# A change to a kernel

A Trainium2 kernel in raw Bass. Each change is traced through the code before it is run; then its result is given, and at the end why.

## The inputs

From the reference program:

~~~python
kernel_name = 'mk_seq_postln_d1_jaxref_r4_ce4fcf'
_drawn_inputs = setup_inputs
def setup_inputs(seed: int=0):
    np.random.seed(seed)
    _w = jnp.asarray
    def _L0_attn_setup():
        import jax, jax.numpy as jnp
        import numpy as np
        B, N, D = (2, 512, 256)
        H, FD, HD = (16, 16, 64)
        ENC = 128
        EPS = 1e-12
        RD = 4.0
        RRD = 2.0
        R2 = float(np.sqrt(2.0))
        def taylor_exp(x):
            x2 = (x[..., :, None] * x[..., None, :]).reshape(*x.shape[:-1], FD * FD) / R2
            return jnp.concatenate([jnp.ones_like(x[..., :1]), x / RRD, x2 / RD], axis=-1)
        key = jax.random.key(seed)
        ks = jax.random.split(key, 7)
        s = 1.0 / np.sqrt(D)
        x = jax.random.normal(ks[0], (B, N, D), dtype=jnp.float32)
        Wq = jax.random.normal(ks[1], (H * FD, D), dtype=jnp.float32) * s
        Wk = jax.random.normal(ks[2], (H * FD, D), dtype=jnp.float32) * s
        Wv = jax.random.normal(ks[3], (H * HD, D), dtype=jnp.float32) * s
        Wk_enc = jax.random.normal(ks[4], (H * FD, D), dtype=jnp.float32) * s
        Wv_enc = jax.random.normal(ks[5], (H * HD, D), dtype=jnp.float32) * s
        Wout = jax.random.normal(ks[6], (D, H * HD), dtype=jnp.float32) * s
        return {'x': x, 'Wq': Wq, 'Wk': Wk, 'Wv': Wv, 'Wk_enc': Wk_enc, 'Wv_enc': Wv_enc, 'Wout': Wout}
    _L0_attn_in = _L0_attn_setup()
    def _L0_ffn_setup():
        import jax, jax.numpy as jnp
        import numpy as np
        E, H, I = (8, 256, 1024)
        B, S = (4, 512)
        key = jax.random.key(seed)
        k0, k1, k2, k3 = jax.random.split(key, 4)
        s = 0.02
        return {'hidden_states': jax.random.normal(k0, (B, S, H), dtype=jnp.float32), 'w1': jax.random.normal(k1, (E, H, I), dtype=jnp.float32) * s, 'b1': jnp.zeros((E, I), dtype=jnp.float32), 'w2': jax.random.normal(k2, (E, I, H), dtype=jnp.float32) * s, 'b2': jnp.zeros((E, H), dtype=jnp.float32), 'wr': jax.random.normal(k3, (H, E), dtype=jnp.float32) * s, 'br': jnp.zeros((E,), dtype=jnp.float32)}
    _L0_ffn_in = _L0_ffn_setup()
    _d = {'L0_attn_x': _L0_attn_in['x'], 'L0_attn_Wq': _L0_attn_in['Wq'], 'L0_attn_Wk': _L0_attn_in['Wk'], 'L0_attn_Wv': _L0_attn_in['Wv'], 'L0_attn_Wk_enc': _L0_attn_in['Wk_enc'], 'L0_attn_Wv_enc': _L0_attn_in['Wv_enc'], 'L0_attn_Wout': _L0_attn_in['Wout'], 'L0_ffn_w1': _L0_ffn_in['w1'], 'L0_ffn_b1': _L0_ffn_in['b1'], 'L0_ffn_w2': _L0_ffn_in['w2'], 'L0_ffn_b2': _L0_ffn_in['b2'], 'L0_ffn_wr': _L0_ffn_in['wr'], 'L0_ffn_br': _L0_ffn_in['br']}
    _x0 = _d['L0_attn_x']
    _d['L0_attn_x'] = jax.random.normal(jax.random.fold_in(jax.random.key(seed), 1), (8, 512, 256), dtype=_x0.dtype)
    del _x0
    return _d
def setup_inputs(seed=0):
    import zlib
    import numpy as np
    out = dict(_drawn_inputs(seed))
    spreads = {'L0_ffn_b1': (0.0, 0.409), 'L0_ffn_b2': (0.0, 0.1), 'L0_ffn_br': (0.0, 0.1)}
    factors = {}
    for name, (base, spread) in spreads.items():
        noise = np.random.default_rng([zlib.crc32(name.encode()), seed]).standard_normal(out[name].shape)
        drawn = base * np.exp(spread * noise) if base else spread * noise
        out[name] = jnp.asarray(drawn.astype(out[name].dtype))
    for name, factor in factors.items():
        out[name] = (out[name] * factor).astype(out[name].dtype)
    return out
~~~

## The kernel

This version passes the check below. Parts that the changes do not touch are left out, as marked.

~~~python
from contextlib import ExitStack
import numpy as np
import concourse.bass as bass
from concourse import mybir
F32 = mybir.dt.float32
F32R = mybir.dt.float32r
BF16 = mybir.dt.bfloat16
I32 = mybir.dt.int32
ALU = mybir.AluOpType
ACT = mybir.ActivationFunctionType
AX = mybir.AxisListType
P = 128
B, N, D = 8, 512, 256
H, FD, HD = 16, 16, 64
NT = N // P
KD = D // P
PAIRS = H // 2
PM = 4
NK = N + P
E, I = 8, 1024
TOK = B * N
TT = TOK // P
IC = I // P
SLOTS = TT + E - 1
CQ = float(1.0 / (4.0 * np.sqrt(2.0)))
HALF_ROOT = float(np.sqrt(0.5))
EPS_Z, EPS_LN = 1e-12, 1e-5
SKIP = 2 * TOK
UNITS, GAPS, WIDTH = 4, 32, 1792
UNIT_BLOCKS = [[(NT, 0, 0)], [(0, 0, 0)], [(3, 384, 0), (1, 128, 128)], [(2, 256, 0)]]
UNIT_AT, UNIT_COLS = [0, 512, 1024, 1536], [512, 512, 512, 256]
FIXED, FIXES = [1, 3, 5, 7], 7
RING, ATT, INV = 4, 12, 4
V_LATE_AT = {0: 0, 2: 1, 4: 2, 5: 3, 6: 4}
QK_AT = {10: 0, 12: 1, 14: 2, 16: 3, 18: 4}
OUT_AT = {15: 0, 20: 1, 21: 2, 22: 3}
V_EARLY_AT = {23: 0, 24: 1, 25: 2, 26: 3, 27: 4}
TURN_AT, ROUTER_AT = {28: 0, 29: 1}, 30
XH_GAP, XL_GAP = 7, 8
INVERT_GAP, NORM_GAP, MOMENTS_GAP, CENTRE_GAP, RSTD_GAP = 1, 6, 24, 26, 25
COPY_UNIT, DEN_UNIT = 3, 2
QH = N // 2
def piece_numbers():
    order = []
    for b in range(B):
        for g in range(GAPS):
            if g in V_LATE_AT:
                order.append((b, "v", NT + 1 + V_LATE_AT[g]))
            if g in QK_AT and b + 1 < B:
                order.append((b + 1, "qk", QK_AT[g]))
            if g in OUT_AT and b > 0:
                order.append((b - 1, "out", OUT_AT[g]))
            if g in V_EARLY_AT and b + 1 < B:
                order.append((b + 1, "v", V_EARLY_AT[g]))
            if g in TURN_AT and b > 0:
                order.append((b - 1, "turn", TURN_AT[g]))
            if g == ROUTER_AT and b > 0:
                order.append((b - 1, "router", 0))
    order += [(B - 1, "turn", k) for k in range(2)] + [(B - 1, "router", 0)]
    return {key: n for n, key in enumerate(order)}
PIECE_NO = piece_numbers()
def attention_and_experts(nc, xT_in, x_in, wqk_in, wv_in, wo_in, w1_in, b1_in, w2_in, b2_in, wr_in, br_in, out):
    ybuf = nc.dram_tensor("attention_rows", [TOK + 1, D], F32).ap()
    inv_rows = nc.dram_tensor("inv_rows", [H, N], F32).ap()
    k_rows = nc.dram_tensor("k_rows", [2, H, 4, FD, NK], F32).ap()
    q_rows = nc.dram_tensor("q_rows", [2, H, 4, FD, N], F32).ap()
    with ExitStack() as ctx:
        def sem(name):
            return ctx.enter_context(nc.semaphore(name))
        logits = ctx.enter_context(nc.sbuf_tensor("logits", [P, TT, E], F32))
        ident = ctx.enter_context(nc.sbuf_tensor("ident", [P, P], F32))
        tables = (
            ctx.enter_context(nc.sbuf_tensor("falling", [P, E], F32)),
            ctx.enter_context(nc.sbuf_tensor("tile_starts", [P, TT], F32)),
            ctx.enter_context(nc.sbuf_tensor("count128", [P, P], F32)),
            ctx.enter_context(nc.sbuf_tensor("before", [P, P], BF16)),
            ctx.enter_context(nc.sbuf_tensor("ones", [P, P], BF16)),
            ctx.enter_context(nc.sbuf_tensor("ones32", [P, TT], F32)),
# ... lines 79 to 82 left out
def attention(nc, sem, xT_in, x_in, wqk_in, wv_in, wo_in, wr_in, br_in, ybuf, inv_rows, k_rows, q_rows,
              logits, ident, tables):
    falling, tile_starts, count128, before, ones, ones32 = tables
    with ExitStack() as ctx:
        def sb(name, shape, dt=F32):
            return ctx.enter_context(nc.sbuf_tensor(name, shape, dt))
        def ps(name, shape):
            return ctx.enter_context(nc.psum_tensor(name, shape, F32))
# ... lines 91 to 98 left out
        kh, kl = sb("kh", [P, 2, NK], F32R), sb("kl", [P, 2, NK], F32R)
        qop = sb("qop", [P, RING, N], F32R)
        kop = sb("kop", [P, RING, NK], F32R)
        values = sb("values", [P, NT + 1, I])
        w = sb("w", [P, 2, 2, WIDTH])
        wsum = sb("wsum", [P, 2, 2, N])
        att = sb("att", [P, ATT, N])
        den_sb = sb("den_sb", [P, QH])
        inv = sb("inv", [P, INV, N])
        y = sb("y", [P, NT, D])
        yT = sb("yT", [P, NT * KD, P])
        mask = sb("mask", [P, 2 * P])
        onehot = sb("onehot", [P, 63])
        of_pair = sb("of_pair", [P, PAIRS])
# ... lines 113 to 118 left out
        slot = [ps("slot0", [P, 2, N]), ps("slot1", [P, 2, N])]
        osum = [ps("osum0", [P, N]), ps("osum1", [P, N])]
        den = ps("den", [P, N])
        piece = ps("piece", [P, N])
        w_loaded = [sem(f"w_loaded{i}") for i in range(7)]
        small_loaded = sem("small_loaded")
        w_split = sem("w_split")
        consts, zeroed, filled, router_made = sem("consts"), sem("zeroed"), sem("filled"), sem("router_tables")
        xT_loaded, y_loaded = sem("xT_loaded"), sem("y_loaded")
        x_split = sem("x_split")
        kq_sent = sem("kq_sent")
        op_ready = [sem(f"op_ready{i}") for i in range(RING // 2)]
        scored, squared, w_ready, wsummed = sem("scored"), sem("squared"), sem("w_ready"), sem("wsummed")
        weighed, att_copied = sem("weighed"), sem("att_copied")
        den_full, den_copied = sem("den_full"), sem("den_copied")
        inverted, inv_out = sem("inverted"), sem("inv_out")
        inv_loaded = [sem(f"inv_loaded{i}") for i in range(INV // 2)]
        normalised = sem("normalised")
        piece_full, piece_read = sem("piece_full"), sem("piece_read")
        qk_hi = sem("qk_hi")
        first_full, first_low, first_copied = sem("first_full"), sem("first_low"), sem("first_copied")
        paired, picked, spread, out_full, out_read = (sem(n) for n in ("paired", "picked", "spread", "out_full",
                                                                       "out_read"))
        y_step, rstd_step, y_ready = sem("y_step"), sem("rstd_step"), sem("y_ready")
        y_stored = sem("y_stored")
        STEPS = 2 * NT
        first_bank = [slot[0][:, 0, :], slot[0][:, 1, :], slot[1][:, 0, :], slot[1][:, 1, :], osum[0][:, :],
                      osum[1][:, :], den[:, :], piece[:, :], osum[0][:, :], osum[1][:, :]]
        spread_bank = [den, osum[0]]
        def staged(n):
            return att[:, 8 + n, :] if n < 3 else att[:, 2 * (n - 3):2 * (n - 3) + 2, :]
        def out_bank(t):
            return slot[t // 2][:, t % 2, 0:D]
        def nth(b, kind, i):
            return PIECE_NO[b, kind, i]
        block = ctx.enter_context(nc.Block())
        @block.sync
        def _(sp):
            def load_x(b):
                if b > 0:
                    sp.wait_ge(x_split, 2 * b)
                sp.dma_start(xT[:, :, :], xT_in[b]).then_inc(xT_loaded, 16)
            def load_rows(b):
                if b > 0:
                    sp.wait_ge(y_stored, 16 * b)
                    sp.wait_ge(piece_full, nth(b - 1, "turn", 1) + 1)
                sp.dma_start(y[:, :, :], x_in[b]).then_inc(y_loaded, 16)
            def send(b, m):
                if b >= 2:
                    for r in range(RING // 2):
                        sp.wait_ge(op_ready[r], 64 * (b - 1))
                heads = slice(8 * m, 8 * m + 8)
                def low_made(i):
                    if b == 0:
                        sp.wait_ge(first_low, i + 1)
                    else:
                        sp.wait_ge(piece_read, nth(b, "qk", i) + 1)
                sp.wait_ge(qk_hi, 5 * b + 3 * m + 1)
# ... lines 177 to 187 left out
            def gather(b, g):
                n = b * PAIRS // 2 + g
                sp.wait_ge(kq_sent, 128 * (2 * b + g // 2 + 1))
                if n >= RING // 2:
                    sp.wait_ge(scored, UNITS * 2 * (n - RING // 2 + 1))
                at, heads = n * 2 % RING, slice(4 * g, 4 * g + 4)
                sp.dma_start(kop[:, at:at + 2, :].bitcast(F32),
                             k_rows[b % 2, heads].rearrange("(p s) c i n -> (s c i) p n", p=2))\
                    .then_inc(op_ready[n % 2], 16)
                sp.dma_start(qop[:, at:at + 2, :].bitcast(F32),
                             q_rows[b % 2, heads].rearrange("(p s) c i n -> (s c i) p n", p=2))\
                    .then_inc(op_ready[n % 2], 16)
            def store_inverse(b):
                sp.wait_ge(inverted, b + 1)
                if b > 0:
                    for i in range(len(inv_loaded)):
                        sp.wait_ge(inv_loaded[i], 32 * b * PAIRS // (2 * len(inv_loaded)))
                for s in range(2):
                    for c in range(2):
                        at = 32 * (2 * s + c)
                        sp.dma_start(inv_rows[PAIRS * s:PAIRS * s + PAIRS, QH * c:QH * c + QH],
                                     den_sb[at:at + PAIRS, :]).then_inc(inv_out, 16)
            def load_inverse(b, g):
                n = b * PAIRS // 2 + g
                if n >= INV // 2:
                    sp.wait_ge(normalised, 2 * (n - INV // 2 + 1))
                at = 2 * n % INV
                sp.wait_ge(inv_out, 64 * (b + 1))
                for s in range(2):
                    rows = inv_rows[PAIRS * s + 2 * g:PAIRS * s + 2 * g + 2, :]
                    sp.dma_start(inv[HD * s:HD * s + HD, at:at + 2, :],
                                 rows.partition_broadcast(HD)).then_inc(inv_loaded[n % (INV // 2)], 16)
            def store_rows(b):
                sp.wait_ge(y_ready, NT * (b + 1))
                sp.dma_start(ybuf[1:TOK + 1, :].rearrange("(b t p) d -> b p t d", p=P, t=NT)[b],
                             y[:, :, :]).then_inc(y_stored, 16)
# ... lines 224 to 259 left out
        def _(pool):
            pool.memset(den_sb[:, :], 0.0).then_inc(zeroed, 1)
            pool.memset(ident[:, :], 0.0).then_inc(filled, 1)
            pool.memset(mask[:, :], 1.0).then_inc(filled, 1)
            pool.memset(onehot[:, :], 0.0).then_inc(filled, 1)
            pool.memset(eps[:, :], EPS_LN).then_inc(filled, 1)
# ... lines 266 to 268 left out
            pool.affine_select(out=ident[:, :], in_=ident[:, :], compare_op=ALU.not_equal, fill=1.0, base=0,
                               pattern=[[-1, P]], channel_multiplier=1).then_inc(consts, 1)
            pool.affine_select(out=mask[:, :].rearrange("p (b c) -> p b c", b=2),
                               in_=mask[:, :].rearrange("p (b c) -> p b c", b=2), compare_op=ALU.is_ge, fill=0.0,
                               base=0, pattern=[[0, 2], [1, P]], channel_multiplier=-1).then_inc(consts, 1)
            pool.memset(onehot[:, 31:32], 1.0).then_inc(consts, 1)
# ... lines 275 to 284 left out
            pool.iota(count128[:, :], [[1, P]], base=0, channel_multiplier=0,
                      allow_small_or_imprecise_dtypes=True).then_inc(router_made, 1)
            pool.memset(ones32[:, :], 1.0).then_inc(router_made, 1)
            pool.memset(ones[:, :], 1.0).then_inc(router_made, 1)
            pool.memset(before[:, :], 1.0).then_inc(router_made, 1)
            pool.wait_ge(router_made, 6)
            pool.affine_select(out=before[:, :], in_=before[:, :], compare_op=ALU.is_gt, fill=0.0, base=0,
                               pattern=[[1, P]], channel_multiplier=-1).then_inc(router_made, 1)
            def add_blocks(n, u):
                src, dst = w[:, n % 2, :, :], wsum[:, n % 2, :, :]
                pool.wait_ge(w_ready, FIXES * n + FIXED[u])
                if u == 1:
                    if n >= 2:
                        pool.wait_ge(den_full, n - 1)
                    pool.tensor_tensor(dst, src[:, :, 0:N], src[:, :, N:2 * N], ALU.add).then_inc(wsummed, 1)
                elif u == 2:
                    pool.wait_ge(wsummed, 4 * n + 1)
                    pool.tensor_tensor(dst[:, :, P:N], dst[:, :, P:N], src[:, :, 2 * N + P:3 * N],
                                       ALU.add).then_inc(wsummed, 1)
                    pool.wait_ge(wsummed, 4 * n + 2)
                    pool.tensor_tensor(dst[:, :, 3 * P:N], dst[:, :, 3 * P:N], src[:, :, 2 * N:2 * N + P],
                                       ALU.add).then_inc(wsummed, 1)
                else:
                    pool.wait_ge(wsummed, 4 * n + 3)
                    pool.tensor_tensor(dst[:, :, 2 * P:N], dst[:, :, 2 * P:N], src[:, :, 3 * N:WIDTH],
                                       ALU.add).then_inc(wsummed, 1)
            def deviation(b):
                pool.wait_ge(y_step, STEPS * (b + 1))
                pool.tensor_tensor(rstd[:, :], mv[:, :, 1], eps[:, :].to_broadcast([P, NT]),
                                   ALU.add).then_inc(rstd_step, 1)
                pool.wait_ge(rstd_step, 2 * b + 1)
                pool.tensor_tensor(rstd[:, :], rstd[:, :], minus_half[:, :].to_broadcast([P, NT]),
                                   ALU.pow).then_inc(rstd_step, 1)
            for u in range(1, UNITS):
                add_blocks(0, u)
            for b in range(B):
                for g in range(GAPS):
                    n, u = b * PAIRS + g // UNITS + 1, g % UNITS
                    if n < B * PAIRS and u > 0:
                        add_blocks(n, u)
                    if b > 0 and g == RSTD_GAP:
                        deviation(b - 1)
            deviation(B - 1)
        @block.scalar
        def _(act):
            def square(n, u):
                at, cols = UNIT_AT[u], UNIT_COLS[u]
                act.wait_ge(scored, UNITS * n + u + 1)
                if n >= 2:
                    act.wait_ge(weighed, UNITS * (n - 2) + u + 1)
                    act.wait_ge(wsummed, 4 * (n - 1))
                act.activation(w[:, n % 2, :, at:at + cols], slot[u % 2][:, :, 0:cols], ACT.Square,
                               bias=HALF_ROOT).then_inc(squared, 1)
            def copy_first(t):
                act.wait_ge(first_full, 5 + t + 1)
                act.activation(values[:, t, 0:512], first_bank[5 + t], ACT.Copy).then_inc(first_copied, 1)
            def copy_values(b, c, t):
                act.wait_ge(piece_full, nth(b, "v", 5 * c + t) + 1)
                act.activation(values[:, t, 512 * c:512 * c + 512], piece[:, :], ACT.Copy).then_inc(piece_read, 1)
            def high_qk(b, i):
                if b == 0:
                    act.wait_ge(first_full, i + 1)
                else:
                    act.wait_ge(piece_full, nth(b, "qk", i) + 1)
                if i == 0 and b > 0:
                    act.wait_ge(kq_sent, 256 * b)
                dst = (qh[:, 0, :], kh[:, 0, 0:N], kh[:, :, N:NK], qh[:, 1, :], kh[:, 1, 0:N])[i]
                bank = first_bank[i] if b == 0 else piece[:, :]
                src = bank[:, 0:2 * P].rearrange("p (m n) -> p m n", m=2) if i == 2 else bank
                act.activation(dst, src, ACT.Copy, scale=CQ if i in (0, 3) else 1.0).then_inc(qk_hi, 1)
            def copy_att(n):
                act.wait_ge(weighed, UNITS * (n + 1))
                if n == 0:
                    act.wait_ge(w_split, 22)
                if n >= ATT:
                    act.wait_ge(piece_full, nth((n - ATT) // PAIRS, "out", NT - 1) + 1)
                act.activation(att[:, n % ATT, :], osum[n % 2][:, :], ACT.Copy).then_inc(att_copied, 1)
            def copy_den(b):
                act.wait_ge(den_full, PAIRS * (b + 1))
                if b > 0:
                    act.wait_ge(inv_out, 64 * b)
                else:
                    act.wait_ge(small_loaded, 64)
                act.activation(den_sb[:, :], den[:, 0:QH], ACT.Identity, bias=EPS_Z).then_inc(den_copied, 1)
            act.wait_ge(xT_loaded, 16)
            act.activation(xh[:, :, :], xT[:, :, :], ACT.Copy).then_inc(x_split, 1)
            for i in range(5):
                high_qk(0, i)
            for t in range(NT + 1):
                copy_first(t)
            for u in range(UNITS):
                square(0, u)
            for b in range(B):
                for g in range(GAPS):
                    p, u = g // UNITS, g % UNITS
                    if g - 1 in V_LATE_AT:
                        copy_values(b, 1, V_LATE_AT[g - 1])
                    if b + 1 < B and g - 1 in QK_AT:
                        high_qk(b + 1, QK_AT[g - 1])
                    if b + 1 < B and g - 1 in V_EARLY_AT:
                        copy_values(b + 1, 0, V_EARLY_AT[g - 1])
                    if b * PAIRS + p + 1 < B * PAIRS:
                        square(b * PAIRS + p + 1, u)
                    if u == COPY_UNIT and b * PAIRS + p > 0:
                        copy_att(b * PAIRS + p - 1)
                copy_den(b)
            copy_att(B * PAIRS - 1)
        @block.vector
        def _(dve):
            def split_qk(n):
                hi, lo = (t[:, n, :, :].rearrange("p k n -> p (k n)") for t in (wqk_h, wqk_l))
                dve.wait_ge(w_loaded[n], 16)
                dve.tensor_copy(hi, staged(n)).then_inc(w_split, 1)
                dve.wait_ge(w_split, 2 * n + 1)
                dve.tensor_tensor(lo, staged(n), hi.bitcast(F32), ALU.subtract).then_inc(w_split, 1)
            def split_v(c, n):
                hi, lo = (t[:, n // 2, n % 2, 512 * c:512 * c + 512] for t in (wv_h, wv_l))
                src = staged(3 + n)[:, c, :]
                dve.wait_ge(w_loaded[3 + n], 16)
                dve.tensor_copy(hi, src).then_inc(w_split, 1)
                dve.wait_ge(w_split, 6 + 2 * (4 * c + n) + 1)
                dve.tensor_tensor(lo, src, hi.bitcast(F32), ALU.subtract).then_inc(w_split, 1)
            def split_x_high(b):
                dve.wait_ge(xT_loaded, 16 * (b + 1))
                dve.wait_ge(piece_full, nth(b - 1, "v", 9) + 1)
                dve.tensor_copy(xh[:, :, :], xT[:, :, :]).then_inc(x_split, 1)
            def split_x_low(b):
                dve.wait_ge(x_split, 2 * b + 1)
                dve.tensor_tensor(xl[:, :, :], xT[:, :, :], xh[:, :, :].bitcast(F32), ALU.subtract).then_inc(x_split, 1)
            def low_qk(b, i):
                dve.wait_ge(qk_hi, 5 * b + i + 1)
                hi = (qh[:, 0, :], kh[:, 0, 0:N], kh[:, :, N:NK], qh[:, 1, :], kh[:, 1, 0:N])[i]
                dst = (ql[:, 0, :], kl[:, 0, 0:N], kl[:, :, N:NK], ql[:, 1, :], kl[:, 1, 0:N])[i]
                bank = first_bank[i] if b == 0 else piece[:, :]
                src = bank[:, 0:2 * P].rearrange("p (m n) -> p m n", m=2) if i == 2 else bank
                dve.scalar_tensor_tensor(dst, src, CQ if i in (0, 3) else 1.0, hi.bitcast(F32), ALU.mult,
                                         ALU.subtract).then_inc(first_low if b == 0 else piece_read, 1)
            def finish_weights(n, u):
                src = w[:, n % 2, :, UNIT_AT[u]:UNIT_AT[u] + UNIT_COLS[u]]
                cut = (0, P, 2 * P, P)[u]
                dve.wait_ge(squared, UNITS * n + u + 1)
                if cut:
                    dve.scalar_tensor_tensor(src[:, :, 0:cut], src[:, :, 0:cut], 0.5,
                                             mask[:, 0:cut].unsqueeze(1).to_broadcast([P, 2, cut]), ALU.add,
                                             ALU.mult).then_inc(w_ready, 1)
                dve.tensor_scalar(src[:, :, cut:], src[:, :, cut:], 0.5, None, ALU.add).then_inc(w_ready, 1)
            def invert(b):
                dve.wait_ge(den_copied, b + 1)
                dve.reciprocal(den_sb[:, :], den_sb[:, :]).then_inc(inverted, 1)
            def normalise(n):
                dve.wait_ge(inv_loaded[n // 2 % (INV // 2)], 32 * (n // INV + 1))
                dve.wait_ge(att_copied, n + 1)
                dve.tensor_tensor(att[:, n % ATT, :], att[:, n % ATT, :], inv[:, n % INV, :],
                                  ALU.mult).then_inc(normalised, 1)
            def pick(p):
                if p == 0:
                    dve.wait_ge(inverted, B)
                    dve.wait_ge(paired, 1)
                dve.tensor_scalar(inv[:, p // 2, QH * (p % 2):QH * (p % 2) + QH], den_sb[:, :], of_pair[:, p:p + 1],
                                  None, ALU.mult).then_inc(picked, 1)
            def normalise_last(p):
                n = (B - 1) * PAIRS + p
                dve.wait_ge(spread, p + 1)
                dve.wait_ge(att_copied, n + 1)
                dve.tensor_tensor(att[:, n % ATT, :], att[:, n % ATT, :], spread_bank[p % 2][:, :],
                                  ALU.mult).then_inc(normalised, 1)
            def residual_last(t):
                dve.wait_ge(out_full, t + 1)
                if t == 0:
                    dve.wait_ge(y_loaded, 16 * B)
                dve.tensor_tensor(y[:, t, :], out_bank(t), y[:, t, :], ALU.add).then_inc(out_read, 1)
                dve.wait_ge(out_read, t + 1)
                dve.bn_stats(stats[:, t, :], y[:, t, :]).then_inc(y_step, 1)
            def residual(b, t):
                dve.wait_ge(piece_full, nth(b, "out", t) + 1)
                dve.wait_ge(y_loaded, 16 * (b + 1))
                dve.tensor_tensor(y[:, t, :], piece[:, 0:D], y[:, t, :], ALU.add).then_inc(piece_read, 1)
                dve.wait_ge(piece_read, nth(b, "out", t) + 1)
                dve.bn_stats(stats[:, t, :], y[:, t, :]).then_inc(y_step, 1)
            def moments(b):
                dve.wait_ge(y_step, STEPS * b + NT)
                for t in range(NT):
                    dve.bn_aggr(mv[:, t, :], stats[:, t, :]).then_inc(y_step, 1)
            def centre(b):
                dve.wait_ge(rstd_step, 2 * b + 2)
                for t in range(NT):
                    dve.tensor_scalar(y[:, t, :], y[:, t, :], mv[:, t, 0:1], rstd[:, t:t + 1], ALU.subtract,
                                      ALU.mult).then_inc(y_ready, 1)
            def copy_turned(b, k):
                dve.wait_ge(piece_full, nth(b, "turn", k) + 1)
                bank = osum[1] if b == B - 1 and k == 1 else piece
                dve.tensor_copy(yT[:, 4 * k:4 * k + 4, :],
                                bank[:, :].rearrange("p (t n) -> p t n", n=P)).then_inc(piece_read, 1)
            def logits_of(b):
                dve.wait_ge(piece_full, nth(b, "router", 0) + 1)
                dve.tensor_tensor(logits[:, bass.ts(b, NT), :], piece[:, 0:NT * E].rearrange("p (t e) -> p t e", e=E),
                                  br[:, :].unsqueeze(1).to_broadcast([P, NT, E]), ALU.add).then_inc(piece_read, 1)
            dve.wait_ge(xT_loaded, 16)
            split_x_low(0)
# ... lines 484 to 486 left out
                low_qk(0, i)
            split_v(0, 0)
            low_qk(0, 3)
            split_v(0, 1)
            low_qk(0, 4)
            split_v(0, 2)
            split_v(0, 3)
            for n in range(4):
                split_v(1, n)
            dve.wait_ge(consts, 5)
            dve.tensor_reduce(of_pair[:, :], ident[:, :].rearrange("p (g q) -> p q g", g=4)[:, 0:PAIRS, :], AX.X,
                              ALU.add).then_inc(paired, 1)
            for u in range(UNITS):
                finish_weights(0, u)
            dve.wait_ge(small_loaded, 64)
            for b in range(B):
                for g in range(GAPS):
                    n, u = b * PAIRS + g // UNITS + 1, g % UNITS
                    if b + 1 < B and g - 1 in QK_AT:
                        low_qk(b + 1, QK_AT[g - 1])
                    if b > 0 and g - 1 in OUT_AT:
                        residual(b - 1, OUT_AT[g - 1])
                    if b > 0 and g - 1 in TURN_AT:
                        copy_turned(b - 1, TURN_AT[g - 1])
                    if b > 0 and g - 1 == ROUTER_AT:
                        logits_of(b - 1)
                    if n < B * PAIRS:
                        finish_weights(n, u)
                    if b + 1 < B and g == XH_GAP:
                        split_x_high(b + 1)
                    if b + 1 < B and g == XL_GAP:
                        split_x_low(b + 1)
                    if b > 0 and g == INVERT_GAP:
                        invert(b - 1)
                    if b > 0 and 0 <= g - NORM_GAP < PAIRS:
                        normalise((b - 1) * PAIRS + g - NORM_GAP)
                    if b > 0 and g == MOMENTS_GAP:
                        moments(b - 1)
                    if b > 0 and g == CENTRE_GAP:
                        centre(b - 1)
            invert(B - 1)
            pick(0)
            pick(1)
            for p in range(PAIRS):
                if p + 2 < PAIRS:
                    pick(p + 2)
                normalise_last(p)
            for t in range(NT):
                residual_last(t)
            moments(B - 1)
            centre(B - 1)
            copy_turned(B - 1, 0)
            copy_turned(B - 1, 1)
            logits_of(B - 1)
        @block.tensor
        def _(pe):
            def three(dst, wh, wl, vh, vl):
                parts = [(wh, vh), (wh, vl), (wl, vh)]
                for n, (a, k) in enumerate((a, k) for a in range(3) for k in range(KD)):
                    last = pe.matmul(dst, parts[a][0](k), parts[a][1](k), start=(n == 0), stop=(n == 3 * KD - 1),
                                     skip_group_check=True)
                return last
            def take_piece(b, kind, i):
                if nth(b, kind, i) > 0:
                    pe.wait_ge(piece_read, nth(b, kind, i))
            def project_qk(b, i):
# ... lines 553 to 557 left out
                if b == 0:
                    pe.wait_ge(w_split, 2 * (which + 1))
                bank = first_bank[i] if b == 0 else piece[:, :]
                for n, m in enumerate(ms):
                    last = three(bank[:, n * cols:(n + 1) * cols],
                                 lambda k: wqk_h[:, which, k, m * P:m * P + P],
                                 lambda k: wqk_l[:, which, k, m * P:m * P + P],
                                 lambda k: xh[:, k, 0:cols], lambda k: xl[:, k, 0:cols])
                last.then_inc(first_full if b == 0 else piece_full, 1)
            def project_values(b, c, t):
                enc = int(t == NT)
                a, cols = 0 if enc else t * P, slice(512 * c, 512 * c + 512)
                first = b == 0 and c == 0
                if not first:
                    take_piece(b, "v", 5 * c + t)
                elif t == 3:
                    pe.wait_ge(first_low, 5)
                elif t == 4:
                    pe.wait_ge(first_copied, 1)
                if b == 0:
                    pe.wait_ge(w_split, (10, 14, 18, 22)[2 * c + enc])
                last = three(first_bank[5 + t] if first else piece[:, :], lambda k: xh[:, k, a:a + P], lambda k: xl[:, k, a:a + P],
                             lambda k: wv_h[:, enc, k, cols], lambda k: wv_l[:, enc, k, cols])
                last.then_inc(first_full if first else piece_full, 1)
            def output(b, t):
                take_piece(b, "out", t)
                if t == 0:
                    pe.wait_ge(normalised, PAIRS * (b + 1))
                    if b == 0:
                        pe.wait_ge(small_loaded, 64)
                for p in range(PAIRS):
                    last = pe.matmul(piece[:, 0:D], att[:, (b * PAIRS + p) % ATT, t * P:t * P + P], wo[:, p, :],
                                     start=(p == 0), stop=(p == PAIRS - 1))
                last.then_inc(piece_full, 1)
            def spread_inverse(p):
                pe.wait_ge(picked, p + 1)
                if p == 0:
                    pe.wait_ge(att_copied, (B - 1) * PAIRS + PAIRS - 1)
                if p >= 2:
                    pe.wait_ge(normalised, (B - 1) * PAIRS + p - 1)
                for c in range(2):
                    last = pe.matmul(spread_bank[p % 2][:, QH * c:QH * c + QH], of_group[:, c, :],
                                     inv[:, p // 2, QH * (p % 2):QH * (p % 2) + QH], start=True, stop=True)
                last.then_inc(spread, 1)
            def output_last(p):
                n = (B - 1) * PAIRS + p
                pe.wait_ge(normalised, n + 1)
                if p == 0:
                    pe.wait_ge(squared, UNITS * PAIRS * B)
                for t in range(NT):
                    last = pe.matmul(out_bank(t), att[:, n % ATT, t * P:t * P + P], wo[:, p, :], start=(p == 0),
                                     stop=(p == PAIRS - 1), skip_group_check=True)
                    if p == PAIRS - 1:
                        last.then_inc(out_full, 1)
            def turn_rows(b, k):
                bank = osum[1] if b == B - 1 and k == 1 else piece
                if bank is piece:
                    take_piece(b, "turn", k)
                else:
                    pe.wait_ge(att_copied, B * PAIRS)
                if k == 0:
                    pe.wait_ge(y_ready, NT * (b + 1))
                for n in range(4):
                    t, c = 2 * k + n // KD, n % KD
                    last = pe.transpose(bank[:, n * P:n * P + P], y[:, t, c * P:c * P + P], ident[:, :])
                last.then_inc(piece_full, 1)
            def router(b):
                take_piece(b, "router", 0)
                for t in range(NT):
                    for k in range(KD):
                        last = pe.matmul(piece[:, t * E:(t + 1) * E], yT[:, t * KD + k, :], wr[:, k, :],
                                         start=(k == 0), stop=(k == KD - 1), skip_group_check=True)
                last.then_inc(piece_full, 1)
            def scores(n, u):
                if u == 0:
                    pe.wait_ge(op_ready[n // 2 % 2], 32 * (n // RING + 1))
                if n == 0 and u < 2:
                    pe.wait_ge(first_low, 2 * u + 2)
                if UNITS * n + u >= 2:
                    pe.wait_ge(squared, UNITS * n + u - 1)
                for j, q0, col in UNIT_BLOCKS[u]:
                    for s in range(2):
                        last = pe.matmul(slot[u % 2][:, s, col:col + N - q0],
                                         kop[HD * s:HD * s + HD, n % RING, j * P:j * P + P],
                                         qop[HD * s:HD * s + HD, n % RING, q0:N], start=True, stop=True,
                                         skip_group_check=True)
                last.then_inc(scored, 1)
            def weigh(n, u):
                p = n % PAIRS
                pe.wait_ge(w_ready, FIXES * n + FIXED[u])
                if u == 0 and n >= 2:
                    pe.wait_ge(att_copied, n - 1)
                if u == 0 and n == 0:
                    pe.wait_ge(first_copied, 5)
                elif u == 0 and p % 4 == 0:
                    pe.wait_ge(piece_read, nth(n // PAIRS, "v", 9 if p else 4) + 1)
                for j, q0, col in UNIT_BLOCKS[u]:
                    for s in range(2):
                        h, at = 2 * p + s, UNIT_AT[u] + col
                        last = pe.matmul(osum[n % 2][HD * s:HD * s + HD, q0:N], values[:, j, h * HD:h * HD + HD],
                                         w[:, n % 2, s, at:at + N - q0], start=(u == 0), stop=(u == UNITS - 1),
                                         skip_group_check=True)
                last.then_inc(weighed, 1)
            def denominators(n):
                b, p = n // PAIRS, n % PAIRS
                pe.wait_ge(wsummed, 4 * n + 4)
                if p == 0 and b > 0:
                    pe.wait_ge(den_copied, b)
                for s in range(2):
                    for c in range(2):
                        at = 32 * (2 * s + c)
                        last = pe.matmul(den[at:at + 32, 0:QH], onehot[:, 31 - p:63 - p],
                                         wsum[:, n % 2, s, QH * c:QH * c + QH], start=(p == 0),
                                         stop=(p == PAIRS - 1), tile_position=(0, at), skip_group_check=True)
                last.then_inc(den_full, 1)
# ... lines 673 to 676 left out
            pe.wait_ge(consts, 5)
            for u in range(UNITS):
                scores(0, u)
            for b in range(B):
                for g in range(GAPS):
                    n, u = b * PAIRS + g // UNITS, g % UNITS
                    if n + 1 < B * PAIRS:
                        scores(n + 1, u)
                    weigh(n, u)
                    if u == DEN_UNIT:
                        denominators(n)
                    if g in V_LATE_AT:
                        project_values(b, 1, V_LATE_AT[g])
                    if b + 1 < B and g in QK_AT:
# ... lines 691 to 707 left out
def experts(nc, sem, w1_in, b1_in, w2_in, b2_in, ybuf, logits, ident, tables, out):
    with ExitStack() as ctx:
        def sb(name, shape, dt=F32):
            return ctx.enter_context(nc.sbuf_tensor(name, shape, dt))
        def ps(name, shape):
            return ctx.enter_context(nc.psum_tensor(name, shape, F32))
# ... lines 714 to 730 left out
EVEN = SLOTS + SLOTS % 2
CODED = 8
LOADED_EARLY = 2
def load_expert(sp, e, w1, w2, w1_in, w2_in, w_sem):
    sp.dma_start(w1[:, e, :, :], w1_in[:, e, :, :]).then_inc(w_sem[e % 2], 16)
    sp.dma_start(w2[:, e, :, :], w2_in[:, e, :, :]).then_inc(w_sem[e % 2], 16)
def route(nc, ctx, sem, w_seq, table_loaded, w_sem, routed, w1, w2, b1, b2, w1_in, w2_in, b1_in, b2_in,
          logits, tables, row_index, out_index, gates, expert_of):
    falling, tile_starts, count128, before, ones, ones32 = tables
    def sb(name, shape, dt=F32):
        return ctx.enter_context(nc.sbuf_tensor(name, shape, dt))
    def ps(name, shape):
        return ctx.enter_context(nc.psum_tensor(name, shape, F32))
# ... lines 744 to 782 left out
    def _(sp):
        sp.dma_start(b1[:, :], b1_in).then_inc(table_loaded, 16)
        sp.dma_start(b2[:, :], b2_in.partition_broadcast(P)).then_inc(table_loaded, 16)
        for e in range(LOADED_EARLY):
            load_expert(sp, e, w1, w2, w1_in, w2_in, w_sem)
        sp.wait_ge(table_loaded, 32)
    @block.gpsimd
    def _(pool):
        pool.iota(token1[:, :], [[P, TT]], base=1, channel_multiplier=1,
                  allow_small_or_imprecise_dtypes=True).then_inc(made, 1)
    @block.scalar
    def _(act):
        act.wait_ge(exp_in, 1)
        act.activation(gate[:, :], second[:, :], ACT.Exp).then_inc(exp_out, 1)
    @block.tensor
    def _(pe):
        pe.wait_ge(counted, 1)
        flat = hot[:, :, :].rearrange("p t e -> p (t e)")
        pe.matmul(ranks[:, :], before[:, :], flat, start=True, stop=True)
        pe.matmul(totals[:, :], ones[:, :], flat, start=True, stop=True).then_inc(counted, 1)
        for t in range(TT):
            if t % (TT // CODED) == 0:
                pe.wait_ge(placed, t // (TT // CODED) + 1)
            last = pe.matmul(found[:, :], in_row[:, t, :], carried[:, t, :, :].rearrange("p a s -> p (a s)"),
                             start=(t == 0), stop=(t == TT - 1))
        last.then_inc(found_all, 1)
# ... lines 809 to 811 left out
        def after(op):
            n[0] += 1
            op.then_inc(step, 1)
            dve.wait_ge(step, n[0])
        def over_e(ap):
            return ap.unsqueeze(2).to_broadcast([P, TT, E])
        def over_t(ap):
            return ap.unsqueeze(1).to_broadcast([P, TT, E])
# ... lines 820 to 884 left out
def run_experts(nc, ctx, sem, w_seq, w1, w2, b1, b2, row_index, out_index, gates, expert_of,
                ybuf, ident, out, w_sem, w1_in, w2_in):
    RING = 4
    UNROLL = 4
    PEELED = 3
    def sb(name, shape, dt=F32):
        return ctx.enter_context(nc.sbuf_tensor(name, shape, dt))
    def ps(name, shape):
        return ctx.enter_context(nc.psum_tensor(name, shape, F32))
# ... lines 894 to 920 left out
    NORM = 4
    FINAL = 4
    def steps(eng, body):
        for s in range(PEELED):
            body(s, s)
        loops = (SLOTS - PEELED - 1) // UNROLL
        with eng.Fori(0, loops) as i:
            for j in range(UNROLL):
                body(i * UNROLL + (PEELED + j), PEELED + j)
        for s in range(PEELED + loops * UNROLL, SLOTS):
            body(s, s)
    def expert(eng, s):
        return eng.value_load(expert_of[0:1, bass.ds(s, 1)], min_val=0, max_val=E - 1)
    block = ctx.enter_context(nc.Block())
    @block.sync
    def _(sp):
        for e in range(LOADED_EARLY, E):
            load_expert(sp, e, w1, w2, w1_in, w2_in, w_sem)
            sp.wait_ge(w_sem[(e - 1) % 2], 32 * ((e - 1) // 2 + 1))
            if e - 1 == LOADED_EARLY - 1:
                sp.sem_inc(w_seq, LOADED_EARLY)
            else:
                sp.sem_inc(w_seq, 1)
        sp.wait_ge(w_sem[(E - 1) % 2], 32 * ((E - 1) // 2 + 1))
        sp.sem_inc(w_seq, 1)
    @block.gpsimd
    def _(pool):
# ... lines 948 to 950 left out
        def gather(s, k):
            pool.tensor_copy(rows_col[:, k % RING:k % RING + 1], row_index[:, bass.ds(s, 1)]).then_inc(indexed, 1)
            pool.wait_ge(indexed, s + 1)
            pool.sem_inc(passed, 1)
            pool.indirect_dma_start(rows[:, k % RING, :], None, ybuf[:, :],
                                    bass.IndirectOffsetOnAxis(ap=rows_col[:, k % RING:k % RING + 1], axis=0))\
                .then_inc(gathered[k % RING], 16)
        def finish(s, k):
            p = k % 2
# ... lines 960 to 963 left out
            pool.wait_ge(norm_step, s * NORM + NORM)
            pool.tensor_tensor(rs[:, p:p + 1], mv[:, p, 1:2], eps[:, :], ALU.add).then_inc(final_step, 1)
            pool.wait_ge(final_step, s * FINAL + 2)
            pool.tensor_tensor(rs[:, p:p + 1], rs[:, p:p + 1], minus_half[:, :], ALU.pow).then_inc(final_step, 1)
# ... lines 968 to 989 left out
    def _(act):
        def turn(s, k):
            act.wait_ge(turned_full, s + 1)
            if not (isinstance(s, int) and s < 2):
                act.wait_ge(up_full, s - 1)
            act.activation(rowsT[:, k % 2, :, :], turned[:, :].rearrange("p (k n) -> p k n", k=KD),
                           ACT.Copy).then_inc(rowsT_ready, 1)
        def body(s, k):
            if not (isinstance(s, int) and s == SLOTS - 1):
                turn(s + 1, k + 1)
            e = expert(act, s)
            act.wait_ge(upT_full, s + 1)
            if not (isinstance(s, int) and s < 2):
                act.wait_ge(down_full, s - 1)
            for c in range(IC):
                act.activation(active[:, k % 2, c, :], upT[:, c * P:(c + 1) * P], ACT.Gelu,
                               bias=b1[:, bass.ds(e * IC + c, 1)]).then_inc(active_ready, 1)
        turn(0, 0)
        steps(act, body)
    @block.vector
    def _(dve):
        def residual(s, k):
            p = k % 2
            e = expert(dve, s)
            dve.wait_ge(down_full, s + 1)
            if not (isinstance(s, int) and s < 2):
                dve.wait_ge(final_step, s * FINAL - FINAL)
            dve.tensor_tensor(result[:, p, :], down[p][:, :], b2[:, bass.ds(e * D, D)], ALU.add).then_inc(down_read, 1)
            dve.wait_ge(down_read, s + 1)
            dve.scalar_tensor_tensor(result[:, p, :], result[:, p, :], gates[:, bass.ds(s, 1)], rows[:, k % RING, :],
                                     ALU.mult, ALU.add).then_inc(norm_step, 1)
            dve.wait_ge(norm_step, s * NORM + 1)
            dve.bn_stats(stats[:, p, :], result[:, p, :]).then_inc(norm_step, 1)
            dve.wait_ge(norm_step, s * NORM + 2)
            dve.sem_inc(dve_passed, 1)
            dve.bn_aggr(mv[:, p, :], stats[:, p, :]).then_inc(norm_step, 1)
            dve.wait_ge(norm_step, s * NORM + 3)
            dve.tensor_scalar(centred[:, p, :], result[:, p, :], mv[:, p, 0:1], None,
                              ALU.subtract).then_inc(norm_step, 1)
        def body(s, k):
            dve.wait_ge(up_full, s + 1)
            if not (isinstance(s, int) and s < 2):
                dve.wait_ge(upT_full, s - 1)
            dve.tensor_copy(inner[:, k % 2, :], up[:, :]).then_inc(inner_ready, 1)
            if not (isinstance(s, int) and s == 0):
                residual(s - 1, k - 1)
# ... lines 1036 to 1038 left out
    def _(pe):
        def turn(s, k):
            pe.wait_ge(gathered[k % RING], (s - k % RING) * (16 // RING) + 16)
            if not (isinstance(s, int) and s == 0):
                pe.wait_ge(rowsT_ready, s)
            for c in range(KD):
                last = pe.transpose(turned[:, c * P:(c + 1) * P], rows[:, k % RING, c * P:(c + 1) * P], ident[:, :])
            last.then_inc(turned_full, 1)
        def second(s, k):
            e = expert(pe, s)
            pe.wait_ge(active_ready, s * IC + IC)
            if not (isinstance(s, int) and s < 2):
                pe.wait_ge(down_read, s - 1)
            for c in range(IC):
                last = pe.matmul(down[k % 2][:, :], active[:, k % 2, c, :], w2[:, bass.ds(e, 1), c, :].rearrange(
                    "p o d -> p (o d)"), start=(c == 0), stop=(c == IC - 1))
            last.then_inc(down_full, 1)
# ... lines 1056 to 1080 left out
_OUT = (B, N, D)
def kernel(**inputs):
# ... lines 1083 to 1087 left out
    def by_row(w):
        return w.T.reshape(KD, P, w.shape[0]).transpose(1, 0, 2)
# ... lines 1090 to 1106 left out
    args = [nc.dram_tensor(k, v.shape, mybir.dt.from_np(v.dtype), kind="ExternalInput").ap() for k, v in arrays.items()]
    out = nc.dram_tensor("out", _OUT, F32, kind="ExternalOutput").ap()
# ... lines 1109 to 1112 left out
~~~

## The check

Each version is built for the chip and then run in the instruction-level simulator with its race detector on. The run must end, and the outputs must be finite and agree with the reference within bounds. A version can fail by a data race, a semaphore race, a deadlock, NaN or inf, wrong values, a read of memory that it has not written, or a refusal by the build. The simulator fills memory that was never written with NaN and refuses most reads of bytes that still belong to an earlier tile.

## Change 1, to the kernel above

~~~diff
--- before.py
+++ after.py
@@ -29,16 +29,16 @@
 UNITS, GAPS, WIDTH = 4, 32, 1792
 UNIT_BLOCKS = [[(NT, 0, 0)], [(0, 0, 0)], [(3, 384, 0), (1, 128, 128)], [(2, 256, 0)]]
 UNIT_AT, UNIT_COLS = [0, 512, 1024, 1536], [512, 512, 512, 256]
-FIXED, FIXES = [1, 3, 5, 7], 7
+FIXED, FIXES = [0, 2, 4, 6], 6
 RING, ATT, INV = 4, 12, 4
-V_LATE_AT = {0: 0, 2: 1, 4: 2, 5: 3, 6: 4}
-QK_AT = {10: 0, 12: 1, 14: 2, 16: 3, 18: 4}
-OUT_AT = {15: 0, 20: 1, 21: 2, 22: 3}
-V_EARLY_AT = {23: 0, 24: 1, 25: 2, 26: 3, 27: 4}
-TURN_AT, ROUTER_AT = {28: 0, 29: 1}, 30
-XH_GAP, XL_GAP = 7, 8
-INVERT_GAP, NORM_GAP, MOMENTS_GAP, CENTRE_GAP, RSTD_GAP = 1, 6, 24, 26, 25
-COPY_UNIT, DEN_UNIT = 3, 2
+V_LATE_AT = {0: 0, 1: 1, 2: 2, 3: 3, 4: 4}
+QK_AT = {9: 0, 11: 1, 13: 2, 15: 3, 17: 4}
+OUT_AT = {18: 0, 20: 1, 22: 2, 24: 3}
+V_EARLY_AT = {19: 0, 21: 1, 23: 2, 25: 3, 27: 4}
+TURN_AT, ROUTER_AT = {29: 0, 30: 1}, 31
+XH_GAP, XL_GAP = 6, 7
+INVERT_GAP, NORM_GAP, MOMENTS_GAP, CENTRE_GAP, RSTD_GAP = 1, 8, 25, 27, 26
+COPY_UNIT, DEN_UNIT = 0, 3
 QH = N // 2
 def piece_numbers():
     order = []
@@ -136,6 +136,8 @@
         normalised = sem("normalised")
         piece_full, piece_read = sem("piece_full"), sem("piece_read")
         qk_hi = sem("qk_hi")
+        mask_in = sem("mask_in")
+        enc_ready = sem("enc_ready")
         first_full, first_low, first_copied = sem("first_full"), sem("first_low"), sem("first_copied")
         paired, picked, spread, out_full, out_read = (sem(n) for n in ("paired", "picked", "spread", "out_full",
                                                                        "out_read"))
@@ -143,7 +145,8 @@
         y_stored = sem("y_stored")
         STEPS = 2 * NT
         first_bank = [slot[0][:, 0, :], slot[0][:, 1, :], slot[1][:, 0, :], slot[1][:, 1, :], osum[0][:, :],
-                      osum[1][:, :], den[:, :], piece[:, :], osum[0][:, :], osum[1][:, :]]
+                      osum[1][:, :], piece[:, :], osum[0][:, :], osum[1][:, :], piece[:, :]]
+        mask_bank = den[:, QH:N]
         spread_bank = [den, osum[0]]
         def staged(n):
             return att[:, 8 + n, :] if n < 3 else att[:, 2 * (n - 3):2 * (n - 3) + 2, :]
@@ -294,6 +297,7 @@
                 src, dst = w[:, n % 2, :, :], wsum[:, n % 2, :, :]
                 pool.wait_ge(w_ready, FIXES * n + FIXED[u])
                 if u == 1:
+                    pool.wait_ge(enc_ready, n + 1)
                     if n >= 2:
                         pool.wait_ge(den_full, n - 1)
                     pool.tensor_tensor(dst, src[:, :, 0:N], src[:, :, N:2 * N], ALU.add).then_inc(wsummed, 1)
@@ -335,6 +339,9 @@
                     act.wait_ge(wsummed, 4 * (n - 1))
                 act.activation(w[:, n % 2, :, at:at + cols], slot[u % 2][:, :, 0:cols], ACT.Square,
                                bias=HALF_ROOT).then_inc(squared, 1)
+            def add_half(n):
+                act.wait_ge(squared, UNITS * n + 1)
+                act.activation(w[:, n % 2, :, 0:N], w[:, n % 2, :, 0:N], ACT.Identity, bias=0.5).then_inc(enc_ready, 1)
             def copy_first(t):
                 act.wait_ge(first_full, 5 + t + 1)
                 act.activation(values[:, t, 0:512], first_bank[5 + t], ACT.Copy).then_inc(first_copied, 1)
@@ -374,6 +381,8 @@
                 copy_first(t)
             for u in range(UNITS):
                 square(0, u)
+                if u == 0:
+                    add_half(0)
             for b in range(B):
                 for g in range(GAPS):
                     p, u = g // UNITS, g % UNITS
@@ -385,6 +394,8 @@
                         copy_values(b + 1, 0, V_EARLY_AT[g - 1])
                     if b * PAIRS + p + 1 < B * PAIRS:
                         square(b * PAIRS + p + 1, u)
+                        if u == 0:
+                            add_half(b * PAIRS + p + 1)
                     if u == COPY_UNIT and b * PAIRS + p > 0:
                         copy_att(b * PAIRS + p - 1)
                 copy_den(b)
@@ -425,7 +436,7 @@
                 dve.wait_ge(squared, UNITS * n + u + 1)
                 if cut:
                     dve.scalar_tensor_tensor(src[:, :, 0:cut], src[:, :, 0:cut], 0.5,
-                                             mask[:, 0:cut].unsqueeze(1).to_broadcast([P, 2, cut]), ALU.add,
+                                             mask_bank[:, 0:cut].unsqueeze(1).to_broadcast([P, 2, cut]), ALU.add,
                                              ALU.mult).then_inc(w_ready, 1)
                 dve.tensor_scalar(src[:, :, cut:], src[:, :, cut:], 0.5, None, ALU.add).then_inc(w_ready, 1)
             def invert(b):
@@ -496,7 +507,9 @@
             dve.wait_ge(consts, 5)
             dve.tensor_reduce(of_pair[:, :], ident[:, :].rearrange("p (g q) -> p q g", g=4)[:, 0:PAIRS, :], AX.X,
                               ALU.add).then_inc(paired, 1)
-            for u in range(UNITS):
+            dve.tensor_copy(mask_bank, mask[:, :]).then_inc(mask_in, 1)
+            dve.wait_ge(mask_in, 1)
+            for u in range(1, UNITS):
                 finish_weights(0, u)
             dve.wait_ge(small_loaded, 64)
             for b in range(B):
@@ -508,9 +521,9 @@
                         residual(b - 1, OUT_AT[g - 1])
                     if b > 0 and g - 1 in TURN_AT:
                         copy_turned(b - 1, TURN_AT[g - 1])
-                    if b > 0 and g - 1 == ROUTER_AT:
-                        logits_of(b - 1)
-                    if n < B * PAIRS:
+                    if b > 1 and g == 0:
+                        logits_of(b - 2)
+                    if n < B * PAIRS and u > 0:
                         finish_weights(n, u)
                     if b + 1 < B and g == XH_GAP:
                         split_x_high(b + 1)
@@ -524,6 +537,7 @@
                         moments(b - 1)
                     if b > 0 and g == CENTRE_GAP:
                         centre(b - 1)
+            logits_of(B - 2)
             invert(B - 1)
             pick(0)
             pick(1)
@@ -570,10 +584,10 @@
                 first = b == 0 and c == 0
                 if not first:
                     take_piece(b, "v", 5 * c + t)
-                elif t == 3:
+                elif t == 2:
                     pe.wait_ge(first_low, 5)
-                elif t == 4:
-                    pe.wait_ge(first_copied, 1)
+                elif t > 2:
+                    pe.wait_ge(first_copied, t - 2)
                 if b == 0:
                     pe.wait_ge(w_split, (10, 14, 18, 22)[2 * c + enc])
                 last = three(first_bank[5 + t] if first else piece[:, :], lambda k: xh[:, k, a:a + P], lambda k: xl[:, k, a:a + P],
@@ -644,7 +658,10 @@
                 last.then_inc(scored, 1)
             def weigh(n, u):
                 p = n % PAIRS
-                pe.wait_ge(w_ready, FIXES * n + FIXED[u])
+                if u == 0:
+                    pe.wait_ge(enc_ready, n + 1)
+                else:
+                    pe.wait_ge(w_ready, FIXES * n + FIXED[u])
                 if u == 0 and n >= 2:
                     pe.wait_ge(att_copied, n - 1)
                 if u == 0 and n == 0:
~~~

### Trace

1. The diff, hunk by hunk.
 - Constants: FIXED/FIXES become [0,2,4,6]/6; V_LATE_AT, QK_AT, OUT_AT (18, 20, 22, 24), V_EARLY_AT (19, 21, 23, 25, 27), TURN_AT, ROUTER_AT and the XH/XL/NORM/MOMENTS/CENTRE/RSTD gaps move; COPY_UNIT goes 3→0, DEN_UNIT 2→3.
 - New semaphores `mask_in`, `enc_ready`; `first_bank[6:10]` becomes piece, osum0, osum1, piece; `mask_bank = den[:, QH:N]`.
 - Pool `add_blocks` u=1 also waits on enc_ready.
 - ACT gains `add_half(n)`, in place on `w[:, n % 2, :, 0:N]`.
 - DVE: the mask is copied into mask_bank and read there; unit 0 leaves finish_weights; `logits_of` moves to the next batch's gap 0, the last deferred call after the loop.
 - PE: `project_values` waits shift; `weigh` u=0 waits on enc_ready.

2. w_ready counts. Units 1, 2, 3 have cut 128, 256, 128 against 512, 512, 256 columns, so each gives two increments: 6 per pair, reaching 6n+2, 6n+4, 6n+6. FIXED and FIXES agree. Unit 0 is signalled by enc_ready, one per pair, and waited for as n+1 by both weigh and Pool's u=1 add. `add_half` waits `squared` 4n+1, so its read follows the square's write on the same engine. Closed.

3. `add_half` passes `bias=0.5` to Identity; the passing code passes floats as bias too (HALF_ROOT, EPS_Z). Whether 0.5 needs preparation in the omitted lines of `kernel` cannot be seen. Left open, without weight in the verdict.

4. First banks. Value tile t uses first_bank[5+t]: osum1, piece, osum0, osum1, piece. Is t=2 on osum0 behind the qk reads of osum0 (i=4)? `pe.wait_ge(first_low, 5)` closes it. t=3 waits first_copied 1 (t=0 copied from osum1), and t=4 waits 2 (t=1 copied from piece). The first late value piece has number 0 and does not wait, but weigh(0,0) waits `first_copied, 5` earlier on PE, so piece is drained. Den is no longer a first bank.

5. Router pieces. PE's router(b-1) belongs to gap 31 of batch b. DVE reads it at gap 0 of batch b+1 through `logits_of(b - 2)`, and logits_of(B-2) follows the loop. For b=1 the router is for batch 0, read in batch 2 at g=0. The next piece, late value 0 at gap 0, waits for that read; DVE reaches it with only already-issued work ahead. No gap is skipped.

6. mask_bank as an operand: scalar_tensor_tensor takes one PSUM tensor and one SBUF tensor, which is legal for VectorE. Does the den group destroy the mask? The Trainium skill's PSUM page states that the first matmul of a group clears status bits over the bank and not data, so columns 256–511 keep the mask. spread_inverse overwrites them only after `picked`, which follows every finish_weights on DVE. Values survive.

7. Are PE writes to den ordered against DVE reads of mask_bank? Den is [128, 512] fp32, 2 KiB, one bank; denominators write all four quadrants, columns 0–255. At gap 3, PE issues scores(1,3), weigh(0,3), denominators(0). DVE's finish_weights(1,3) waits only `squared` 8, which follows scores(1,3). Nothing orders it with denominators(0), which waits wsummed 4. The byte ranges are disjoint, yet the PSUM page says two engines in one bank and quadrant at once collide even at disjoint columns. So there is an unordered same-bank pair; it needs actual overlap in time, or a detector working by bank.

8. The att ring under the new schedule. `copy_att(b * PAIRS + p - 1)` now runs at u=0, gap 4p. ATT=12, so copy_att(12) is the first with `n >= ATT`: it overwrites att[:, 0], which output(0, ·) reads, and waits `piece_full >= nth(0, "out", 3) + 1`. It runs when 8b+p-1 = 12, so b=1, p=5, gap 20. OUT_AT puts out piece 3 of batch 0 at gap 24 of b=1. Can PE reach gap 24 while ACT stands at gap 20?

9. State of ACT at gap 20, b=1: it did copy_values(2,0,0) (g-1=19), square(14,0) giving squared=57, add_half(14), then stops in copy_att(12). It performs neither square(14,1) nor copy_values(2,0,1), which belongs to ACT gap 22.

10. PE from gap 20. output(0,1) is issued. Gap 21: scores(14,1) waits squared 4·14+1-1 = 56, met; weigh(13,1) is met; early value 1 waits for the read of output(0,1), which DVE's residual(0,1) at gap 21 gives before DVE stops in finish_weights(14,1) on squared 58. Gap 22: scores(14,2) waits squared 57, met. output(0,2) takes the piece bank after early value 1, whose reader is the stopped ACT; take_piece waits for it. Even past that, gap 23's scores(14,3) waits squared 58, and gap 24's printed order puts weigh(14,0) with `att_copied >= 13` ahead of any output piece.

11. Is there an escape? piece_full is raised only by PE's pieces in order, so value nth(0,"out",3)+1 needs output(0,3) itself. Only ACT copies early value 1 and only ACT squares. The omitted PE lines hold the piece calls, but weigh precedes them in the printed loop and each blocking wait is printed. In the old schedule copy_att(12) ran at gap 23 and out piece 3 at gap 22, so the wait was met. The new combination, COPY_UNIT=0 with OUT_AT ending at 24, closes a cycle: ACT waits for PE, PE waits for ACT.

12. Normalisation is no way around: normalise(0..7) runs at gaps 8–15, output t=0 at gap 18 waits 8; these are met before the stop. Values early writes follow weigh(·) of pairs 0–3 by gap 15, so they are ordered.

13. Weighing. The circular wait in batch 1 at gap 20 arises on every schedule. The den/mask bank sharing of step 7 comes earlier in the run, but depends on overlap or on bank-granular detection with disjoint bytes, so it ranks second; the unseen bias constant is third. The forecast is a hang: ACT in copy_att(12), PE at output(0,2), DVE at finish_weights(14,1).

Verdict before the run: it deadlocks (chance of passing: 3 in 100).

### Result

The version failed with a data race.

~~~text
PsumBankConflict: PSUM bank conflict (core 0): DVE READ(den) and the earlier PE WRITE(den) both use PSUM bank 6, partitions 0-31, and nothing orders them: the earlier instruction is PE instruction #115 and engine DVE is only synchronized with PE instructions through #88.
Prior Instruction I-4433 :  PE Matmult wait:S[wsummed]>=4 out=[dt.float32@den_set:[[512, 32], [1, 256]]] in=[dt.float32@wsum_set:[[2048, 128], [1, 256]], dt.float32@onehot_set+31:[[63, 128], [1, 32]]] start_tensor_calc=True stop_tensor_calc=False tile_size=(128, 32) tile_position=(0, 0) 
Current Instruction I-3107 : DVE TensorScalarPtr wait:S[squared]>=6 out=[dt.float32@w_set+4096:[[7168, 128], [1792, 2], [1, 128]]] in=[dt.float32@w_set+4096:[[7168, 128], [1792, 2], [1, 128]], 0.5, dt.float32@den_set+256:[[512, 128], [0, 2], [1, 128]]] op0=AluOpType.add reverse0=False op1=AluOpType.mult reverse1=False apply_transpose=False is_tensor_scalar_addr=False is_scalar_tensor_tensor=True is_tensor_tensor_scan=False negate_second_output=False  update:S[w_ready]++1
~~~

## Trying a fix

Step 7 holds: PE #115, denominators(0) on `wsummed>=4`, writes den's bank 6 while I-3107, finish_weights(1,1) on `squared>=6`, reads `mask_bank` there. All eight banks are taken; the mask must stay in SBUF. Steps 8–11 also hold: output piece 3 must precede copy_att(12)'s wait.

~~~diff
--- before.py
+++ after.py
@@ -34,6 +34,6 @@
 V_LATE_AT = {0: 0, 1: 1, 2: 2, 3: 3, 4: 4}
 QK_AT = {9: 0, 11: 1, 13: 2, 15: 3, 17: 4}
-OUT_AT = {18: 0, 20: 1, 22: 2, 24: 3}
-V_EARLY_AT = {19: 0, 21: 1, 23: 2, 25: 3, 27: 4}
+OUT_AT = {16: 0, 18: 1, 19: 2, 20: 3}
+V_EARLY_AT = {21: 0, 22: 1, 23: 2, 25: 3, 27: 4}
 TURN_AT, ROUTER_AT = {29: 0, 30: 1}, 31
 XH_GAP, XL_GAP = 6, 7
@@ -137,5 +137,4 @@
         piece_full, piece_read = sem("piece_full"), sem("piece_read")
         qk_hi = sem("qk_hi")
-        mask_in = sem("mask_in")
         enc_ready = sem("enc_ready")
         first_full, first_low, first_copied = sem("first_full"), sem("first_low"), sem("first_copied")
@@ -147,5 +146,4 @@
         first_bank = [slot[0][:, 0, :], slot[0][:, 1, :], slot[1][:, 0, :], slot[1][:, 1, :], osum[0][:, :],
                       osum[1][:, :], piece[:, :], osum[0][:, :], osum[1][:, :], piece[:, :]]
-        mask_bank = den[:, QH:N]
         spread_bank = [den, osum[0]]
         def staged(n):
@@ -437,5 +435,5 @@
                 if cut:
                     dve.scalar_tensor_tensor(src[:, :, 0:cut], src[:, :, 0:cut], 0.5,
-                                             mask_bank[:, 0:cut].unsqueeze(1).to_broadcast([P, 2, cut]), ALU.add,
+                                             mask[:, 0:cut].unsqueeze(1).to_broadcast([P, 2, cut]), ALU.add,
                                              ALU.mult).then_inc(w_ready, 1)
                 dve.tensor_scalar(src[:, :, cut:], src[:, :, cut:], 0.5, None, ALU.add).then_inc(w_ready, 1)
@@ -508,6 +506,4 @@
             dve.tensor_reduce(of_pair[:, :], ident[:, :].rearrange("p (g q) -> p q g", g=4)[:, 0:PAIRS, :], AX.X,
                               ALU.add).then_inc(paired, 1)
-            dve.tensor_copy(mask_bank, mask[:, :]).then_inc(mask_in, 1)
-            dve.wait_ge(mask_in, 1)
             for u in range(1, UNITS):
                 finish_weights(0, u)
~~~

DVE no longer touches den, and `consts` still covers the SBUF mask. Output pieces at gaps 16, 18, 19 and 20 need only normalise(7) at gap 15 and DVE reads through gap 20, so copy_att(12) at gap 20 finds piece 3 without needing a later ACT step. Early values still follow weigh of pairs 0 to 3. The risk is the left-out order of SP and PE calls, which likely follows the piece numbers; a pass is expected. Chance of passing: 83 in 100.

The patched version passed the check.

The run confirms that no bank conflict or hang is left, though not on a chip. The patch cures the fault and gives up the PSUM mask, the change's output gaps and its first two early-value gaps. No run tested the gap hunk alone. "DVE no longer touches den" is too wide: `normalise_last` reads it, after `spread`. "need only" omits `qk_hi` from ACT. "The mask must stay in SBUF" is too strong: semaphores that order the accesses to den were another way, which was not tried. The SP and PE call order was guessed.

## Why change 1 failed

The message and the Trainium skill's PSUM page give the rule: accesses to one bank and quadrant by two engines need an order, even at disjoint columns. Before the change the weights' mask came from SBUF, and DVE read den only in `normalise_last`, behind `spread`.

On a chip, overlap in time would raise PSUM_COLLISION and can corrupt the mask read, per the PSUM page. Whether these two overlap is not run.

The trace in hindsight. Step 13 went wrong. It let the den sharing rank second because it "depends on overlap or on bank-granular detection with disjoint bytes". Step 7 had already quoted the bank rule and found "Nothing orders it with denominators(0)". An unordered pair was enough for the checker, and it sits in batch 0, while the hang waits for batch 1.

Step 7 also examined only unit 3 of pair 1; the reported reader is unit 1, whose `dve.wait_ge(squared, UNITS * n + u + 1)` covers still less of PE. Walking pair 1 from its first finished unit would have found it.

The hang of steps 8 to 11 recounts correctly with the left-out PE piece calls taken at their gaps, but no run reached it. The patched version removes it by issuing output piece 3 at gap 20, ahead of every early value, so the wait in `copy_att(12)` can be met.

To carry over. When an operand moves into spare columns of a PSUM bank, check for an order between every two accesses to one quadrant of that bank by different engines; disjoint columns do not excuse a missing order. Rank such an unordered pair by its first occurrence, ahead of a hang in a later batch.
